# A change to a kernel

A Trainium2 kernel in raw Bass. Each change is traced through the code before it is run; then its result is given, and at the end why.

## The inputs

The reference program's inputs, by name, type and shape:

~~~text
x: float32 [8, 256, 256]
ctx_1024: float32 [8, 256, 256]
mask_1x1xSxS2_ik0: int32 [1, 1, 256, 256]
L0_attn_Wq: float32 [256, 256]
L0_attn_bq: float32 [256]
L0_attn_Wk: float32 [256, 256]
L0_attn_bk: float32 [256]
L0_attn_Wv: float32 [256, 256]
L0_attn_bv: float32 [256]
L0_attn_Wo: float32 [256, 256]
L0_attn_bo: float32 [256]
L0_xattn_Wv: float32 [256, 256]
L0_xattn_bv: float32 [256]
L0_xattn_Wk: float32 [256, 256]
L0_xattn_bk: float32 [256]
L0_xattn_Wq: float32 [256, 256]
L0_xattn_bq: float32 [256]
L0_xattn_Wo: float32 [256, 256]
L0_xattn_bo: float32 [256]
L0_ffn_Wg: float32 [256, 8]
L0_ffn_W1: float32 [8, 256, 1024]
L0_ffn_b1: float32 [8, 1024]
L0_ffn_W2: float32 [8, 1024, 256]
L0_ffn_b2: float32 [8, 256]
~~~

## The kernel

This version passes the check below. Parts that the changes do not touch are left out, as marked.

~~~python
from contextlib import ExitStack
from functools import partial
import concourse.bass as bass
from concourse import mybir
F32 = mybir.dt.float32
F32R = mybir.dt.float32r
BF16 = mybir.dt.bfloat16
I32 = mybir.dt.int32
U32 = mybir.dt.uint32
ALU = mybir.AluOpType
ACT = mybir.ActivationFunctionType
AX = mybir.AxisListType
P = 128
NB = 8
S = 256
D = 256
KT = D // P
H = 16
HD = D // H
NE = 8
FF = 1024
FT = FF // P
TT = NB * S // P
# ... lines 24 to 29 stand in the diff
CHUNK = 2
# ... lines 31 to 36 stand in the diff
    def __init__(self, j, u):
        self.j, self.u = j, u
        self.v = 2 * j + u
        self.p = u
    def back(self, k):
        n = self.u - k
        return Step(self.j + n // 2, n % 2)
    def inside(self, count):
        return not isinstance(self.v, int) or 0 <= self.v < count
def pipeline(eng, count, lag, body, first=2, ahead=0):
# ... lines 47 to 54 left out
def wait_count(eng, sem, count, apart):
    if apart is not None and not isinstance(count, int):
# ... lines 57 to 64 left out
    def at(self, inst):
        inst.then_inc(self.sem, self.unit)
    def wait(self, eng, step, k=None, apart=None):
        if isinstance(step.v, int) and step.v < 0:
            return
        n = self.per if k is None else k + 1
        wait_count(eng, self.sem, step.j * (2 * self.per * self.unit) + (step.u * self.per + n) * self.unit, apart)
# ... lines 72 to 74 left out
    def at(self, inst, step):
        inst.then_inc(self.sems[step.p], 16)
    def wait(self, eng, step, apart=None):
        if isinstance(step.v, int) and step.v < 0:
            return
        wait_count(eng, self.sems[step.p], step.j * (16 * self.per) + 16 * self.per, apart)
# ... lines 81 to 83 left out
class Core:
    def __init__(self, nc, t, out, ctx):
        self.nc, self.t, self.out, self.ctx = nc, t, out, ctx
        self.e, self.m, self.hi, self.lo = {}, {}, {}, {}
        self.xn_dram = nc.dram_tensor("xn_rows", (NB * S, D), F32).ap()
        self.choice_dram = nc.dram_tensor("choice_rows_dram", (2 * NB * S, D), F32).ap()
def sem(core, name):
    return core.ctx.enter_context(core.nc.semaphore(name))
def event(core, name, per=1):
    return Event(sem(core, name), per)
def dma_event(core, name, per=1):
    return ParityDma([sem(core, f"{name}{i}") for i in range(2)], per)
def run(core):
    nc, t = core.nc, core.t
    core.psum = [core.ctx.enter_context(nc.psum_tensor(f"bank{i}", [P, 512], F32)) for i in range(8)]
    top = nc.sbuf_usable_end
    core.base = (nc.sbuf_base + 63) // 64 * 64
    core.cursor = core.base
    core.top = top
# ... lines 103 to 105 left out
    core.attention_end = core.cursor
    core.cursor = shared_end
# ... lines 108 to 117 left out
    for name, (engine, setup, routing, finish) in programs.items():
        @engine
        def _(eng, name=name, setup=setup, routing=routing, finish=finish):
# ... lines 121 to 127 left out
def buffer(core, name, free, dt=F32, parts=P):
# ... lines 129 to 136 left out
def plan_shared(core):
    core.ident = buffer(core, "ident", [P])
    core.ones = buffer(core, "ones", [P])
    core.x2 = buffer(core, "x2", [TT, D])
    core.logits = buffer(core, "logits", [TT, NE])
    core.gate_w = buffer(core, "gate_w", [KT, NE])
    core.top8 = buffer(core, "top8", [TT, 8])
    core.idx8 = buffer(core, "idx8", [TT, 8], U32)
    core.tile_expert = buffer(core, "tile_expert", [MAX_TILES + 1], I32)
    core.tile_loads = buffer(core, "tile_loads", [MAX_TILES + 1], I32)
    core.gather_idx = buffer(core, "gather_idx", [MAX_TILES], U32)
    core.scatter_idx = buffer(core, "scatter_idx", [MAX_TILES], U32)
    core.slot_weight = buffer(core, "slot_weight", [MAX_TILES])
def plan_attention(core):
    sb = partial(buffer, core)
    core.ident_bf = sb("ident_bf", [P], BF16)
    core.neg_half = sb("neg_half", [P])
    core.ctx_in = sb("ctx_in", [KT, D])
    core.xn = sb("xn", [KT, D])
    core.xn_cross = sb("xn_cross", [KT, D])
    core.xn_ffn = sb("xn_ffn", [KT, D])
# ... lines 158 to 167 stand in the diff
    core.k_stack = [sb(f"k_stack{i}", [H // KT, S], F32R) for i in range(2)]
    core.v_aug = [sb(f"v_aug{i}", [KT, H, 32]) for i in range(2)]
    core.exp_ring = sb("exp_ring", [8, 2, S])
# ... lines 171 to 183 stand in the diff
    core.moments = sb("moments", [3, KT, 2])
    core.rstd = sb("rstd", [3, KT])
    core.minus_half = sb("minus_half", [KT])
    core.neg_ksq = sb("neg_ksq", [KT])
    core.r_den = sb("r_den", [KT])
    core.row_max = sb("row_max", [KT, H])
    core.max_hi = sb("max_hi", [S], F32R)
# ... lines 191 to 197 stand in the diff
    core.b1_cols = sb("b1_cols", [NE * FT])
    core.b2_row = sb("b2_row", [NE * D])
    core.slots_in = [sb(f"slots_in{i}", [D]) for i in range(2)]
    core.slots_t = [sb(f"slots_t{i}", [KT, P]) for i in range(2)]
    core.hid_t = [sb(f"hid_t{i}", [FT, P]) for i in range(2)]
    core.y = [sb(f"y{i}", [D]) for i in range(2)]
    core.b1_tile = [sb(f"b1_tile{i}", [FT]) for i in range(2)]
    after = core.cursor
    core.gather_now = [sb(f"gather_now{i}", [1], U32) for i in range(2)]
    core.scatter_now = [sb(f"scatter_now{i}", [1], U32) for i in range(2)]
    core.choice = sb("choice", [TT, 2])
    core.onehot = sb("onehot", [2, TT, NE])
    core.both = sb("both", [TT, NE])
    core.running = [sb(f"running{i}", [TT, NE]) for i in range(2)]
    core.slot_of = sb("slot_of", [TT, NE])
    core.picked = sb("picked", [TT, NE])
    core.slot = sb("slot", [2, TT])
    core.cmp16 = sb("cmp16", [NE, 16])
    core.tiles_of = [sb(f"tiles_of{i}", [NE]) for i in range(2)]
    core.first_slot = sb("first_slot", [NE])
    core.cmp_tiles = sb("cmp_tiles", [MAX_TILES + 1, NE - 1])
    core.expert_f = sb("expert_f", [MAX_TILES + 1])
    core.loads_f = sb("loads_f", [MAX_TILES + 1])
    core.iota_i = sb("iota_i", [P], I32)
    core.iota_f = sb("iota_f", [P])
    core.iota_p = sb("iota_p", [TT], I32)
    core.token_f = sb("token_f", [2, TT])
    core.strict = sb("strict", [P])
    core.delta = sb("delta", [TT])
    core.ex = sb("ex", [TT])
    core.one_plus = sb("one_plus", [TT])
    core.weight = sb("weight", [2, TT])
    core.slot_tile = sb("slot_tile", [2, TT])
    core.slot_row = sb("slot_row", [2, TT])
    core.own_tiles = sb("own_tiles", [NE])
    core.slot_int, core.tile_int, core.row_int = (sb(n, [2, TT], I32) for n in ("slot_int", "tile_int", "row_int"))
    core.weight_hi, core.weight_lo = sb("weight_hi", [2, TT], F32R), sb("weight_lo", [2, TT])
    tables = core.cursor
    core.row_hot = [sb(f"row_hot{j}", [TT // 2, P], F32R) for j in range(2)]
    core.tile_hot = sb("tile_hot", [TT // 2, COLS])
    core.tile_vals = [sb(f"tile_vals{j}", [TT // 2, 3, COLS], F32R) for j in range(2)]
    tables_end = core.cursor
    core.cursor = tables
    core.w1_now = [sb(f"w1_now{i}", [KT * FF]) for i in range(2)]
    core.cursor = max(core.cursor, tables_end)
    core.slot_id = sb("slot_id", [MAX_TILES])
    core.slot_tmp = sb("slot_tmp", [4, MAX_TILES])
    places = core.top // 32 * 32 - NE * PLACE * 4
    assert places >= core.cursor and places + (NE - EARLY) * PLACE * 4 >= core.attention_end
    core.cursor = places
    core.experts_w = sb("experts_w", [NE * PLACE])
    core.cursor = places
    core.choice_rows = [sb(f"choice_rows{i}", [2, CHUNK, D]) for i in range(CHUNKS)]
def make_events(core):
# ... lines 252 to 260 stand in the diff
    core.m["stacked"] = dma("m_stacked", 2)
    core.xn_stored = dma("xn_stored")
    per = dict(
# ... lines 264 to 274 stand in the diff
    )
    for n, k in per.items():
        core.e[n] = ev("e_" + n, k)
    core.r = {n: sem(core, "r_" + n) for n in
              "best vec pool act both prefix delta ex slots table idx b1_in b1_t b1_cols".split()}
    core.rows_in, core.rows_out = dma_event(core, "rows_in"), dma_event(core, "rows_out")
# ... lines 281 to 283 left out
        core.m[n] = ev("m_" + n, k)
    core.sums, core.stored = sem(core, "sums"), sem(core, "stored")
    core.choice_in = [sem(core, f"choice_in{c}") for c in range(CHUNKS)]
def loads(core, eng, dst, src, sem):
    eng.dma_start(dst, src).then_inc(sem, 16)
def x2_of(core, b):
    return core.x2[:, bass.ds(b.v * KT, KT), :]
def setup_sync(core, e):
    t, E = core.t, core.E
    x_rows = t["x"].rearrange("b (t p) d -> p (b t) d", p=P)
    for b in range(2):
# ... lines 295 to 307 stand in the diff
                               *(w[:, k, :].rearrange("p (c d i) -> p c d i", c=KT, d=HD) for w in (hi, lo))))
        else:
            pieces.append((raw, hi[:, :, :], lo[:, :, :]))
    return pieces
def setup_scalar(core, e):
    t, E = core.t, core.E
    mask = t["mask_1x1xSxS2_ik0"].rearrange("a b q k -> (a b q) k")
    loads(core, e, core.mask_int, mask.rearrange("(t p) k -> p t k", p=P), E["mask_in"])
    for (m, n), dst in core.bias_col.items():
        with core.nc.allow_non_contiguous_dma("256 bias values, one per partition"):
            for k in range(KT):
                if m == "xattn":
# ... lines 320 to 322 left out
                loads(core, e, dst[:, k:k + 1], col, E["consts_in"])
    for (m, n), dst in core.bias_row.items():
        row = t[f"L0_{m}_{n}"].rearrange("(a n) -> a n", a=1)
        loads(core, e, dst[:, :], row.partition_broadcast(P), E["consts_in"])
    loads(core, e, core.gate_w[:, :, :], t["L0_ffn_Wg"].rearrange("(k p) n -> p k n", p=P), E["consts_in"])
    e.wait_ge(E["neg_mask"], 2)
    e.activation(core.mask_k[:, :, :], core.psum[7][:, :], ACT.Copy).then_inc(E["masks_ready"], 1)
def setup_gpsimd(core, e):
    E, pool = core.E, core.E["const_pool"]
    e.memset(core.ident[:, :], 0.0).then_inc(pool, 1)
    e.wait_ge(pool, 1)
    e.affine_select(out=core.ident[:, :], in_=core.ident[:, :], compare_op=ALU.not_equal, fill=1.0,
                    base=0, pattern=[[-1, P]], channel_multiplier=1).then_inc(pool, 1)
    e.memset(core.ones[:, :], 1.0).then_inc(pool, 1)
# ... lines 337 to 339 left out
    e.tensor_copy(core.ident_bf[:, :], core.ident[:, :]).then_inc(pool, 1)
    for i in range(2):
        e.memset(core.v_aug[i][:, :, :, :], 0.0).then_inc(pool, 1)
# ... lines 343 to 348 stand in the diff
    for p in range(2):
        for r in range(2):
            row = QROWS + r
            e.dma_start(core.k_stack[p][row:row + 1, :, :].bitcast(F32),
                        core.one_rows[0:1, :].bitcast(F32).rearrange("a (o s) -> a o s", o=1)
                        .to_broadcast([1, H // KT, S])).then_inc(E["prior_pool"], 16)
    for p in range(2):
        e.memset(core.q_stack[p][:, :, :, :].bitcast(F32), 0.0).then_inc(E["stacks_zero"], 1)
def setup_vector(core, e):
    E = core.E
    e.wait_ge(E["mask_in"], 16)
    e.tensor_scalar(core.mask_q[:, :, :], core.mask_int, 0.0, MASKED, ALU.is_equal, ALU.mult)\
        .then_inc(E["neg_mask"], 1)
def setup_tensor(core, e):
    E = core.E
    e.wait_ge(E["const_pool"], 11)
    e.wait_ge(E["neg_mask"], 1)
    for kt in range(KT):
        for qt in range(KT):
            mm = e.matmul(core.psum[7][:, kt * S + qt * P:kt * S + (qt + 1) * P],
                          core.mask_q[:, qt, kt * P:(kt + 1) * P], core.ident_bf[:, :], start=True, stop=True)
    mm.then_inc(E["neg_mask"], 1)
def split_weights(core, name, e, first, count, loads_sem, loads_count):
    E, pieces = core.E, weight_pieces(core)
    if name == "scalar":
        e.wait_ge(E[loads_sem], loads_count)
    for i in range(first, first + count):
        raw, hi, lo = pieces[i]
        if name == "scalar":
            e.activation(hi, raw, ACT.Copy).then_inc(E["weights_split"], 1)
        elif name == "vector":
            e.wait_ge(E["weights_split"], i + 1)
            e.tensor_tensor(lo, raw, hi.bitcast(F32), ALU.subtract).then_inc(E["const_vec"], 1)
# ... lines 382 to 389 stand in the diff
        if b.inside(NB):
            fn(core, name, eng, b, it, *args)
    if name == "sync" and isinstance(it.v, int) and it.v == 1:
        for x in range(EARLY):
# ... lines 394 to 406 stand in the diff
        loads(core, eng, core.x2[:, 2 * KT:, :], rows[:, 2 * KT:, :], core.E["x_rest"])
    at(1, st_scores, 2)
    at(2, st_heads_transposed)
# ... lines 410 to 419 left out
    at(0, st_rbf_out)
    at(1, st_scores, 6)
    at(2, st_moments, 2)
# ... lines 423 to 433 stand in the diff
    at(0, st_project, "ck")
    at(0, st_cross_value)
    at(2, st_router_transpose)
# ... lines 437 to 439 left out
    at(0, st_project, "cq")
# ... lines 441 to 444 left out
    if name == "vector" and isinstance(it.v, int) and it.v == NB:
        core.e["gate"].wait(eng, it.back(2))
# ... lines 447 to 457 left out
def st_moments(core, name, eng, b, it, n):
    stats, eps_done, rstd_done, done = (core.e[f"ln{n}{x}"] for x in ("_stats", "_eps", "_rstd", ""))
    if name == "vector":
        src = core.x1[:, :, :] if n == 1 else x2_of(core, b)
        if n == 0:
            if isinstance(b.v, int) and b.v < 2:
                eng.wait_ge(core.E[f"x_first{b.v}"], 16)
            else:
                eng.wait_ge(core.E["x_rest"], 16)
        elif n == 1:
            core.e["x1"].wait(eng, b, apart=core.apart)
        else:
            core.e["x2"].wait(eng, b, apart=core.apart)
# ... lines 471 to 475 left out
    elif name == "gpsimd":
        stats.wait(eng, b, apart=core.apart)
        eps_done.at(eng.tensor_scalar(core.rstd[:, n, :], core.moments[:, n, :, 1], EPS, None, ALU.add))
        eps_done.wait(eng, b)
        rstd_done.at(eng.tensor_tensor(core.rstd[:, n, :], core.rstd[:, n, :], core.minus_half[:, :], ALU.pow))
def st_normalise(core, name, eng, b, it, n):
    rstd_done, done = core.e[f"ln{n}_rstd"], core.e[f"ln{n}"]
    if name == "vector":
        src = core.x1[:, :, :] if n == 1 else x2_of(core, b)
        dst = (core.xn, core.xn_cross, core.xn_ffn)[n]
        rstd_done.wait(eng, b)
        if n == 0:
            core.e["p_xnT"].wait(eng, b.back(1))
        elif n == 1:
            core.e["p_xcT"].wait(eng, b.back(1))
        else:
            core.e["p_xfT"].wait(eng, b.back(1))
            core.xn_stored.wait(eng, b.back(1))
        for t in range(KT):
            done.at(eng.tensor_scalar(dst[:, t, :], src[:, t, :], core.moments[:, n, t, 0:1],
# ... lines 496 to 502 stand in the diff
        core.e["p_ctxT"].wait(eng, b.back(1), apart=core.apart)
        rows = core.t["ctx_1024"].rearrange("b (t p) d -> b p t d", p=P)
        core.ctx_loaded.at(eng.dma_start(core.ctx_in[:, :, :], rows[b.v]), b)
    elif name == "sync" and n == 2:
        done.wait(eng, b, apart=core.apart)
        rows = core.xn_dram.rearrange("(b t p) d -> b p t d", p=P, t=KT)
        core.xn_stored.at(eng.dma_start(rows[b.v], core.xn_ffn[:, :, :]), b)
def st_transpose(core, name, eng, b, it, which):
# ... lines 511 to 514 left out
    done, hi, lo = (core.e[x] for x in (f"p_{which}", f"{which}_hi", f"{which}_lo"))
    ps = core.psum[bank]
    if name == "tensor":
        if which == "xnT":
            if b.back(3).inside(NB):
# ... lines 520 to 524 left out
        elif which == "ctxT":
            core.e["e1"].wait(eng, b, 1)
        elif which == "xcT":
            if b.back(2).inside(NB):
                core.e["xfT"].wait(eng, b.back(2), 0)
# ... lines 530 to 536 stand in the diff
            {"xnT": core.e["ln0"], "hT": core.e["headsN"], "xcT": core.e["ln1"]}[which].wait(eng, b)
        for c in range(KT):
            for t in range(KT):
                mm = eng.transpose(ps[:, c * S + t * P:c * S + (t + 1) * P], src[:, t, c * P:(c + 1) * P],
                                   core.ident[:, :])
        done.at(mm)
    elif name == "scalar":
        done.wait(eng, b)
        if which == "xnT":
            core.e["p_cq"].wait(eng, b.back(1), 0)
        elif which == "hT":
            if b.back(-1).inside(NB):
# ... lines 549 to 551 left out
        elif which == "ctxT":
            if b.back(2).inside(NB):
                core.e["p_y2"].wait(eng, b.back(2), 0)
# ... lines 555 to 561 stand in the diff
        if which == "xnT":
            core.e["p_cq"].wait(eng, b.back(1), 0)
        elif which == "hT":
            if b.back(-1).inside(NB):
# ... lines 566 to 568 left out
        elif which == "ctxT":
            if b.back(2).inside(NB):
                core.e["p_y2"].wait(eng, b.back(2), 0)
# ... lines 572 to 578 stand in the diff
    terms = [(lh, rh) for (lh, _), (rh, _) in zip(left, right)]
    terms += [(lh, rl) for (lh, _), (_, rl) in zip(left, right)]
    terms += [(ll, rh) for (_, ll), (rh, _) in zip(left, right)]
    for i, (a, b) in enumerate(terms):
        mm = eng.matmul(out, a, b, start=start and i == 0, stop=stop and i == len(terms) - 1,
                        skip_group_check=skip)
    return mm
def st_project(core, name, eng, b, it, which):
    m, n, bank, tr = {
        "q": ("attn", "q", 0, 0), "k": ("attn", "k", 1, 0),
        "ck": ("xattn", "k", 2, 1), "cq": ("xattn", "q", 1, 0),
    }[which]
    hi, lo = core.hi[which], core.lo[which]
    done, rounded, split = (core.e[x] for x in (f"p_{which}", f"{which}_hi", f"{which}_split"))
    bias = core.bias_col[m, "b" + n]
    source = {"q": core.e["xnT_lo"], "k": core.e["xnT_lo"], "ck": core.e["ctxT_lo"], "cq": core.e["xcT_lo"]}[which]
    ps = core.psum[bank]
    if name == "tensor":
# ... lines 597 to 600 left out
        elif which == "cq":
            core.e["cv"].wait(eng, b, 1)
        elif which == "ck":
            core.e["ctxT_lo"].wait(eng, b, 0)
        source.wait(eng, b)
        w_hi, w_lo = core.w[m, "W" + n]
# ... lines 607 to 612 left out
    elif name == "scalar":
        done.wait(eng, b)
        if which in ("q", "k"):
            core.e["p_s1"].wait(eng, b.back(1))
# ... lines 617 to 620 left out
        for c in range(KT):
            rounded.at(eng.activation(hi[:, c, :], ps[:, c * S:(c + 1) * S], ACT.Identity,
                                      bias=bias[:, c:c + 1]))
        if which in ("q", "k"):
            if which == "k":
                core.e["p_ksq"].wait(eng, b.back(1))
# ... lines 627 to 629 left out
    elif name == "gpsimd" and which == "q":
        core.e["q_square"].wait(eng, b)
        core.e["q_norm"].at(eng.tensor_tensor(core.q_sq[:, 0, :], core.q_sq[:, 0, :], core.q_sq[:, 1, :], ALU.add))
    elif name == "vector":
        if which == "q":
            core.e["q_square"].wait(eng, b)
        elif which == "k":
            core.e["k_square"].wait(eng, b)
        else:
            rounded.wait(eng, b)
        for c in range(KT):
            split.at(eng.scalar_tensor_tensor(lo[:, c, :], ps[:, c * S:(c + 1) * S], bias[:, c:c + 1],
                                              hi[:, c, :].bitcast(F32), ALU.add, ALU.subtract))
    elif name == "sync" and which in ("ck", "cq"):
        split.wait(eng, b, apart=core.apart)
        core.e["t_tile"].wait(eng, b.back(2), apart=core.apart)
        if which == "cq" and isinstance(b.v, int) and b.v < 2:
            eng.wait_ge(core.E["stacks_zero"], b.v + 1)
        for r in range(3):
            for c in range(KT):
                rows = slice((3 * c + r) * HD, (3 * c + r + 1) * HD)
                if which == "cq":
                    part = (hi, hi, lo)[r]
                    core.q_stacked.at(eng.dma_start(core.q_stack[b.p][rows, c, :, :].bitcast(F32),
                                                    part[:, c, :].bitcast(F32)), b)
                else:
                    part = (hi, lo, hi)[r]
                    core.k_stacked.at(eng.dma_start(core.k_stack[b.p][rows, :, :].bitcast(F32),
                                                    part[:, c, :].bitcast(F32)), b)
def st_value(core, name, eng, b, it):
# ... lines 660 to 686 stand in the diff
        if b.back(2).inside(NB):
            core.e["headsN"].wait(eng, b.back(2), 0)
        else:
            core.e["q_square"].wait(eng, b, 1)
            core.e["q_split"].wait(eng, b, 1)
        core.e["k_square"].wait(eng, b)
        for kt in range(KT):
            for c in range(KT):
                mm = eng.matmul(ps[:, kt:kt + 1], core.k_sq[:, c, kt * P:(kt + 1) * P], core.ones[:, 0:1],
                                start=c == 0, stop=c == KT - 1)
        core.e["p_ksq"].at(mm)
    elif name == "vector":
        core.e["p_ksq"].wait(eng, b)
        core.e["e1"].wait(eng, b.back(1))
        core.e["ksq"].at(eng.tensor_scalar(core.neg_ksq[:, :], ps[:, 0:KT], -1.0, None, ALU.mult))
# ... lines 702 to 708 stand in the diff
        for kt in range(KT):
            out = ps[:, kt * S:(kt + 1) * S]
            eng.matmul(out, core.neg_half[:, :], core.q_sq[:, 0, :], start=True, stop=False)
            rows = slice(kt * P, (kt + 1) * P)
            mm = split_product(
                eng, out, [(core.hi["k"][:, c, rows], core.lo["k"][:, c, rows]) for c in range(KT)],
                [(core.hi["q"][:, c, :], core.lo["q"][:, c, :]) for c in range(KT)], start=False)
        core.e["p_s1"].at(mm)
    elif name == "scalar":
        core.e["p_s1"].wait(eng, b)
# ... lines 719 to 730 stand in the diff
def st_rbf_split(core, name, eng, b, it):
    if name == "vector":
        core.e["p_hi"].wait(eng, b)
# ... lines 734 to 740 stand in the diff
        else:
            core.e["k_square"].wait(eng, b, 1)
# ... lines 743 to 796 stand in the diff
        core.e["resid1"].at(eng.tensor_tensor(x2_of(core, b), core.x1[:, :, :], bias, ALU.add))
# ... lines 798 to 804 stand in the diff
            mm = split_product(
                eng, ps[:, t * D:(t + 1) * D],
                [(core.tr_hi[1][:, c, rows], core.tr_lo[1][:, c, rows]) for c in range(KT)],
                [(w_hi[:, c, :], w_lo[:, c, :]) for c in range(KT)])
        core.e["p_cv"].at(mm)
    elif name == "vector":
        core.e["p_cv"].wait(eng, b)
        core.e["av"].wait(eng, b.back(2))
        for t in range(KT):
            core.e["cv"].at(eng.tensor_tensor(
                core.v_aug[b.p][:, t, :, 0:HD], ps[:, t * D:(t + 1) * D].rearrange("p (h d) -> p h d", h=H),
                core.bias_row["xattn", "bv"][:, :].rearrange("p (h d) -> p h d", h=H), ALU.add))
def st_scores(core, name, eng, b, it, i):
    q_stack, k_stack = core.q_stack[b.p], core.k_stack[b.p]
    for c in range(KT):
        n = 2 * i + c
        ps = core.psum[3 + n % 4]
        if name == "tensor":
# ... lines 823 to 831 left out
            for qt in range(KT):
                mm = eng.matmul(ps[:, qt * S:(qt + 1) * S], q_stack[0:QROWS, c, i, qt * P:(qt + 1) * P],
# ... lines 834 to 840 left out
            core.e["maxed"].at(eng.tensor_reduce(core.row_max[:, :, h], ps[:, :].rearrange("p (t k) -> p t k", t=KT),
                                                 AX.X, ALU.max))
def st_maxima(core, name, eng, b, it):
# ... lines 844 to 850 stand in the diff
        for qt in range(KT):
            mm = eng.transpose(ps[0:H, qt * P:(qt + 1) * P], core.row_max[:, qt, :], core.ident[:, :])
        core.e["p_max"].at(mm)
    elif name == "scalar":
        core.e["p_max"].wait(eng, b)
        core.m["stacked"].wait(eng, b.back(1))
        core.e["m_hi"].at(eng.activation(core.max_hi[0:H, :], ps[0:H, 0:S], ACT.Copy, scale=-1.0))
    elif name == "vector":
        core.e["m_hi"].wait(eng, b)
        core.e["m_lo"].at(eng.scalar_tensor_tensor(core.max_lo[0:H, :], ps[0:H, 0:S], -1.0,
                                                   core.max_hi[0:H, :].bitcast(F32), ALU.mult, ALU.subtract))
    elif name == "sync":
        for r, part in enumerate((core.max_hi, core.max_lo)):
# ... lines 864 to 867 left out
            row = QROWS + r
            core.m["stacked"].at(eng.dma_start(core.q_stack[b.p][row:row + 1, :, :, :].bitcast(F32),
                                               part[0:H, :].bitcast(F32)), b)
def st_exps(core, name, eng, b, it, i):
    rows = QROWS + 2
    for c in range(KT):
        n = 2 * i + c
        ps = core.psum[3 + n % 4]
# ... lines 876 to 898 left out
    ps = core.psum[7]
# ... lines 900 to 907 left out
        for kt in range(KT):
# ... lines 909 to 919 left out
def st_heads_transposed(core, name, eng, b, it):
    for qt in range(KT):
        ps = core.psum[qt]
        if name == "tensor":
            if qt == 0:
                if b.back(-2).inside(NB):
                    core.e["q_square"].wait(eng, b.back(-2), 1)
                    core.e["q_split"].wait(eng, b.back(-2), 1)
# ... lines 928 to 931 left out
            elif qt == 1:
                if b.back(-2).inside(NB):
                    core.e["k_square"].wait(eng, b.back(-2), 1)
                    core.e["k_split"].wait(eng, b.back(-2), 1)
# ... lines 936 to 944 left out
        elif name == "vector":
            core.e["p_headsT"].wait(eng, b, qt)
            view = ps[:, :].rearrange("p (h d) -> p h d", h=H)
            core.e["r_heads"].at(eng.reciprocal(core.r_heads[:, qt, :], view[:, :, HD]))
            core.e["r_heads"].wait(eng, b, qt)
# ... lines 950 to 954 left out
def st_output(core, name, eng, b, it):
    ps = core.psum[0]
    if name == "tensor":
        if b.back(-2).inside(NB):
            core.e["ksq"].wait(eng, b.back(-2), 0)
# ... lines 960 to 962 left out
        w_hi, w_lo = core.w["xattn", "Wo"]
        for t in range(KT):
            rows = slice(t * P, (t + 1) * P)
# ... lines 966 to 973 left out
        core.e["x2"].at(eng.tensor_tensor(x2_of(core, b), ps[:, :].rearrange("p (t n) -> p t n", t=KT),
                                       x2_of(core, b), ALU.add))
def st_router_transpose(core, name, eng, b, it):
    ps = core.psum[0]
    if name == "tensor":
        if b.back(-1).inside(NB):
            core.e["m_lo"].wait(eng, b.back(-1), 0)
        else:
            core.e["x2"].wait(eng, b, 0)
# ... lines 983 to 993 left out
    ps = core.psum[2]
# ... lines 995 to 1017 left out
def routing_sync(core, e):
    t, r = core.t, core.r
    for x in range(NE):
        rows = t["L0_ffn_b1"][NE - 1 - x].rearrange("(f p) -> f p", p=P)
        e.dma_start(core.b1_rows[x * FT:(x + 1) * FT, :], rows).then_inc(r["b1_in"], 16)
    for x in range(NE):
        row = t["L0_ffn_b2"][NE - 1 - x:NE - x, :]
        loads(core, e, core.b2_row[:, x * D:(x + 1) * D], row.partition_broadcast(P), core.E["experts_b"])
    for x in range(EARLY, NE):
        e.wait_ge(core.E["experts_in"], 32 * x)
# ... lines 1028 to 1030 left out
    for n, part in (("W1", place[:, 0:KT * FF]), ("W2", place[:, KT * FF:])):
# ... lines 1032 to 1034 left out
def routing_gpsimd(core, e):
# ... lines 1036 to 1042 left out
    e.tensor_scalar(core.token_f[:, 1, :], core.token_f[:, 0, :], float(NB * S), None, ALU.add).then_inc(pool, 1)
    e.affine_select(out=core.strict[:, :], in_=core.ones[:, :], compare_op=ALU.is_gt, fill=0.0, base=0,
                    pattern=[[1, P]], channel_multiplier=-1).then_inc(pool, 1)
def routing_scalar(core, e):
    e.wait_ge(core.r["delta"], 1)
    e.activation(core.ex[:, :], core.delta[:, :], ACT.Exp).then_inc(core.r["ex"], 1)
def routing_tensor(core, e):
# ... lines 1050 to 1054 left out
    e.matmul(core.psum[1][:, 0:TT * NE], core.ones[:, :], flat, start=True, stop=True).then_inc(r["prefix"], 1)
    e.wait_ge(r["b1_in"], 16 * NE)
    n = NE * FT
    e.transpose(core.psum[3][:, 0:n], core.b1_rows[0:n, :], core.ident[0:n, 0:n]).then_inc(r["b1_t"], 1)
# ... lines 1059 to 1073 left out
def routing_vector(core, e):
# ... lines 1075 to 1190 left out
    e.tensor_copy(core.b1_cols[:, :], core.psum[3][:, 0:NE * FT]).then_inc(r["b1_cols"], 1)
# ... lines 1192 to 1207 left out
    e.wait_ge(core.E["experts_b"], 16 * NE)
def experts(core, name, eng, it):
    def at(lag, fn):
        b = it.back(lag)
        if b.inside(MAX_TILES):
            fn(core, name, eng, b)
# ... lines 1214 to 1226 left out
    core.rows_in.wait(eng, b.back(2), apart=core.apart)
# ... lines 1228 to 1234 left out
    core.rows_out.wait(eng, b.back(2), apart=core.apart)
# ... lines 1236 to 1239 left out
        core.choice_dram, bass.IndirectOffsetOnAxis(ap=core.scatter_now[b.p][:, :], axis=0),
        core.y[b.p][:, :], None, bounds_check=2 * NB * S - 1, oob_is_err=False), b)
def ex_rows_t(core, name, eng, b):
    ps = core.psum[0]
# ... lines 1244 to 1254 left out
def ex_weights(core, name, eng, b):
    if name == "vector":
        x = expert_of(core, eng, b)
        loads_due = eng.value_load(core.tile_loads[0:1, bass.ds(b.v, 1)], min_val=32 * EARLY, max_val=32 * NE)
        eng.wait_ge(core.E["experts_in"], loads_due)
        core.m["hid"].wait(eng, b.back(2))
        core.m["w1"].at(eng.tensor_copy(core.w1_now[b.p][:, :], core.experts_w[:, bass.ds(x * PLACE, KT * FF)]))
def ex_hidden(core, name, eng, b):
    half_tiles = FT // 2
    banks = [core.psum[1 + 2 * b.p + half] for half in range(2)]
# ... lines 1265 to 1294 left out
    ps = core.psum[5 + b.p]
# ... lines 1296 to 1319 left out
def finish_sync(core, e):
# ... lines 1321 to 1323 left out
    rows = core.choice_dram.rearrange("(j t p) d -> p j t d", j=2, p=P)
    out = core.out.rearrange("b (t p) d -> p (b t) d", p=P)
    for c in range(CHUNKS):
        tiles = slice(c * CHUNK, (c + 1) * CHUNK)
        for j in range(2):
            e.dma_start(core.choice_rows[c][:, j, :, :], rows[:, j, tiles, :]).then_inc(core.choice_in[c], 16)
    for c in range(CHUNKS):
        tiles = slice(c * CHUNK, (c + 1) * CHUNK)
        e.wait_ge(core.sums, 2 * (c + 1))
        e.dma_start(out[:, tiles, :], core.x2[:, tiles, :]).then_inc(core.stored, 16)
    e.wait_ge(core.stored, 16 * CHUNKS)
def finish_vector(core, e):
    for c in range(CHUNKS):
        rows = core.x2[:, c * CHUNK:(c + 1) * CHUNK, :]
        for j in range(2):
# ... lines 1339 to 1342 left out
            e.tensor_tensor(rows, rows, core.choice_rows[c][:, j, :, :], ALU.add).then_inc(core.sums, 1)
# ... lines 1344 to 1358 left out
~~~

## The check

Each version is built for the chip and then run in the instruction-level simulator with its race detector on. The run must end, and the outputs must be finite and agree with the reference within bounds. A version can fail by a data race, a semaphore race, a deadlock, NaN or inf, wrong values, a read of memory that it has not written, or a refusal by the build. The simulator fills memory that was never written with NaN and refuses most reads of bytes that still belong to an earlier tile.

## Change 1, to the kernel above

~~~diff
--- before.py
+++ after.py
@@ -24,6 +24,7 @@
 EPS = 1e-5
 MASKED = -(2.0 ** 120)
 WEIGHTS = [(m, n) for m in ("attn", "xattn") for n in ("Wq", "Wk", "Wv", "Wo")]
+SPLIT_WEIGHTS = [w for w in WEIGHTS if w not in (("attn", "Wv"), ("attn", "Wo"))]
 ATT_LAG = 2
 MOE_LAG = 4
 PLACE = KT * FF + FT * D
@@ -31,6 +32,7 @@
 CHUNKS = NB * S // P // CHUNK
 EARLY = 1
 QROWS = 2 * 3 * HD
+VCOLS = D + 2
 MAX_TILES = (2 * NB * S + NE * (P - 1)) // P
 COLS = (MAX_TILES + 1) // 2 * 2
 class Step:
@@ -158,10 +160,11 @@
     core.x1 = sb("x1", [KT, D])
     core.tr_hi = [sb(f"tr_hi{i}", [KT, S], F32R) for i in range(2)]
     core.tr_lo = [sb(f"tr_lo{i}", [KT, S], F32R) for i in range(2)]
-    core.full = [sb(f"full{i}", [KT, S]) for i in range(2)]
-    for n in ("q", "k", "v", "cq", "ck", "p"):
+    core.full = sb("full", [KT, S])
+    for n in ("q", "k", "cq", "ck", "p"):
         core.hi[n] = sb(n + "_hi", [KT, S], F32R)
         core.lo[n] = sb(n + "_lo", [KT, S], F32R)
+    core.hi["v"], core.lo["v"] = sb("v_hi", [KT, VCOLS], F32R), sb("v_lo", [KT, VCOLS], F32R)
     core.q_sq, core.k_sq = sb("q_sq", [KT, S]), sb("k_sq", [KT, S])
     core.prob = sb("prob", [KT, S])
     core.q_stack = [sb(f"q_stack{i}", [KT, H // KT, S], F32R) for i in range(2)]
@@ -171,13 +174,13 @@
     core.heads_t = sb("heads_t", [4, S])
     core.heads = sb("heads", [KT, D])
     core.w = {}
-    for n in ("Wq", "Wk", "Wv", "Wo"):
-        for m in ("attn", "xattn"):
-            core.w[m, n] = (sb(f"{m}{n}h", [KT, D], F32R), sb(f"{m}{n}l", [KT, D], F32R))
+    for m, n in SPLIT_WEIGHTS + [("attn", "Wvo")]:
+        core.w[m, n] = (sb(f"{m}{n}h", [KT, D], F32R), sb(f"{m}{n}l", [KT, D], F32R))
+    core.value_bias = sb("value_bias", [KT, P])
     core.bias_row = {k: sb("bias_" + "_".join(k), [D])
-                     for k in (("attn", "bv"), ("attn", "bo"), ("xattn", "bv"), ("xattn", "bo"))}
+                     for k in (("attn", "bo"), ("xattn", "bv"), ("xattn", "bo"))}
     core.bias_col = {k: sb("bias_" + "_".join(k), [KT])
-                     for k in (("attn", "bq"), ("attn", "bk"), ("xattn", "bq"), ("xattn", "bk"))}
+                     for k in (("attn", "bq"), ("attn", "bk"), ("attn", "bv"), ("xattn", "bq"), ("xattn", "bk"))}
     core.mask_q = sb("mask_q", [KT, S], BF16)
     core.mask_k = sb("mask_k", [KT, S], BF16)
     core.stats = sb("stats", [3, KT, 6])
@@ -191,7 +194,7 @@
     core.max_lo = sb("max_lo", [S], F32R)
     core.r_heads = sb("r_heads", [KT, H])
     core.one_rows = sb("one_rows", [S], F32R, parts=1)
-    core.mask_int = core.full[0][:, :, :].bitcast(I32)
+    core.mask_int = core.full[:, :, :].bitcast(I32)
 def plan_experts(core):
     sb = partial(buffer, core)
     core.b1_rows = sb("b1_rows", [P])
@@ -252,9 +255,10 @@
     ev = partial(event, core)
     dma = partial(dma_event, core)
     E = core.E = {}
-    for n in "x_first0 x_first1 x_rest consts_in weights weights_rest mask_in experts_in experts_b".split():
+    for n in "x_first0 x_first1 x_rest consts_in weights weights_value weights_rest mask_in experts_in experts_b".split():
         E[n] = sem(core, n)
-    for n in "const_pool const_vec weights_split masks_ready neg_mask prior_pool stacks_zero".split():
+    for n in ("const_pool const_vec weights_split masks_ready neg_mask prior_pool stacks_zero "
+              "value_ones value_bias value_t value_t_copied value_product value_hi value_lo output_bias").split():
         E[n] = sem(core, n)
     core.ctx_loaded = dma("ctx_loaded")
     core.q_stacked, core.k_stacked = dma("q_stacked", 6), dma("k_stacked", 6)
@@ -264,11 +268,11 @@
         ln0_stats=4, ln0_eps=1, ln0_rstd=1, ln0=2, ln1_stats=4, ln1_eps=1, ln1_rstd=1, ln1=2,
         ln2_stats=4, ln2_eps=1, ln2_rstd=1, ln2=2,
         xb=1, resid1=1,
-        p_xnT=1, p_q=1, p_k=1, p_v=1, p_ksq=1, p_s1=1, p_o=1, p_den=1, p_y=1, p_xcT=1, p_cq=1,
+        p_xnT=1, p_q=1, p_k=1, p_v=1, p_ksq=1, p_s1=1, p_o=2, p_xcT=1, p_cq=1,
         p_ctxT=1, p_ck=1, p_cv=1, p_max=1, p_headsT=2, p_hT=1, p_y2=1, p_xfT=1, p_gate=1,
         s_tile=16, t_tile=16, av=4,
-        xnT_hi=1, xnT_lo=1, q_hi=2, k_hi=2, v_full=1, q_square=2, q_norm=1, k_square=2,
-        q_split=2, k_split=2, v_hi=1, v_split=1, ksq=1, e1=2, e2=1, p_hi=1, p_split=1, oT_hi=1, oT_lo=1, den=1, x1=2,
+        xnT_hi=1, xnT_lo=1, q_hi=2, k_hi=2, q_square=2, q_norm=1, k_square=2,
+        q_split=2, k_split=2, v_hi=1, v_split=1, ksq=1, e1=2, e2=1, p_hi=1, p_split=1, den=2, x1=2,
         xcT_hi=1, xcT_lo=1, cq_hi=2, cq_split=2, ctxT_hi=1, ctxT_lo=1, ck_hi=2, ck_split=2,
         cv=2, maxed=16, m_hi=1, m_lo=1, exp=16, av_out=2, r_heads=2, headsN=2, hT_hi=1, hT_lo=1,
         x2=1, xfT=1, gate=1,
@@ -295,13 +299,13 @@
         loads(core, e, core.x2[:, b * KT:(b + 1) * KT, :], x_rows[:, b * KT:(b + 1) * KT, :], E[f"x_first{b}"])
     for i, (m, n) in enumerate(WEIGHTS):
         loads(core, e, raw_weight(core, i), t[f"L0_{m}_{n}"].rearrange("(k p) n -> p k n", p=P),
-                   E["weights" if i < 3 else "weights_rest"])
+                   E["weights" if i < 2 else "weights_value" if i < 4 else "weights_rest"])
 def raw_weight(core, i):
     return core.exp_ring[:, i, :, :]
 def weight_pieces(core):
     pieces = []
-    for i, key in enumerate(WEIGHTS):
-        raw, (hi, lo) = raw_weight(core, i), core.w[key]
+    for key in SPLIT_WEIGHTS:
+        raw, (hi, lo) = raw_weight(core, WEIGHTS.index(key)), core.w[key]
         if key in (("xattn", "Wq"), ("xattn", "Wk")):
             for k in range(KT):
                 pieces.append((raw[:, k, :].rearrange("p (i c d) -> p c d i", c=KT, d=HD),
@@ -343,6 +347,8 @@
     e.wait_ge(pool, 8)
     for i in range(2):
         e.memset(core.v_aug[i][:, :, :, HD:HD + 1], 1.0).then_inc(pool, 1)
+    for part, value in ((core.hi["v"], 1.0), (core.lo["v"], 0.0)):
+        e.memset(part[:, :, D:].bitcast(F32), value).then_inc(E["value_ones"], 1)
     e.wait_ge(pool, 3)
     e.tensor_copy(core.one_rows[:, :], core.ones[0:1, 0:1].to_broadcast([1, S])).then_inc(pool, 1)
     e.wait_ge(pool, 11)
@@ -382,8 +388,49 @@
     if name == "tensor" and first == 0:
         e.wait_ge(E["const_vec"], count)
         e.wait_ge(E["prior_pool"], 64)
+        e.wait_ge(E["value_ones"], 2)
         e.wait_ge(E["masks_ready"], 1)
-        e.wait_ge(E["consts_in"], 16 * 13)
+        e.wait_ge(E["consts_in"], 16 * 14)
+def combine_values(core, name, e):
+    E = core.E
+    raw_v, raw_o = (raw_weight(core, WEIGHTS.index(("attn", n))) for n in ("Wv", "Wo"))
+    value_t = core.heads_t[:, 0:KT, :]
+    hi, lo = core.w["attn", "Wvo"]
+    if name == "tensor":
+        e.wait_ge(E["weights_value"], 32)
+        for m in range(KT):
+            for k in range(KT):
+                mm = e.transpose(core.psum[7][:, m * D + k * P:m * D + (k + 1) * P], raw_v[:, k, m * P:(m + 1) * P],
+                                 core.ident[:, :])
+        mm.then_inc(E["value_t"], 1)
+        e.wait_ge(E["value_bias"], KT)
+        for m in range(KT):
+            mm = e.matmul(core.psum[4][:, 0:D], core.value_bias[:, m, :], raw_o[:, m, :],
+                          start=m == 0, stop=m == KT - 1)
+        e.wait_ge(E["value_t_copied"], 1)
+        for k in range(KT):
+            for m in range(KT):
+                mm = e.matmul(core.psum[3][:, k * D:(k + 1) * D], value_t[:, m, k * P:(k + 1) * P], raw_o[:, m, :],
+                              start=m == 0, stop=m == KT - 1)
+        mm.then_inc(E["value_product"], 1)
+        e.wait_ge(E["value_lo"], 1)
+    elif name == "scalar":
+        e.wait_ge(E["value_t"], 1)
+        e.activation(value_t, core.psum[7][:, :], ACT.Copy).then_inc(E["value_t_copied"], 1)
+        e.wait_ge(E["value_product"], 1)
+        e.activation(hi[:, :, :], core.psum[3][:, :], ACT.Copy).then_inc(E["value_hi"], 1)
+    elif name == "vector":
+        e.wait_ge(E["consts_in"], 16 * 14)
+        for m in range(KT):
+            e.tensor_scalar(core.value_bias[:, m, :], core.ones[:, :], core.bias_col["attn", "bv"][:, m:m + 1],
+                            None, ALU.mult).then_inc(E["value_bias"], 1)
+        e.wait_ge(E["value_hi"], 1)
+        e.tensor_tensor(lo[:, :, :], core.psum[3][:, :], hi[:, :, :].bitcast(F32), ALU.subtract)\
+            .then_inc(E["value_lo"], 1)
+        row = core.bias_row["attn", "bo"]
+        e.tensor_tensor(row[:, :], core.psum[4][:, 0:D], row[:, :], ALU.add).then_inc(E["output_bias"], 1)
+    elif name == "gpsimd":
+        e.wait_ge(E["output_bias"], 1)
 def attention(core, name, eng, it):
     def at(lag, fn, *args):
         b = it.back(lag)
@@ -394,13 +441,14 @@
             load_expert(core, eng, x, core.E["experts_in"])
     starting = isinstance(it.v, int) and it.v == 0
     if starting:
-        split_weights(core, name, eng, 0, 3, "weights", 16 * 3)
+        split_weights(core, name, eng, 0, 2, "weights", 16 * 2)
     at(1, st_scores, 0)
     at(0, st_project, "q")
     at(1, st_scores, 1)
     at(0, st_project, "k")
     if starting:
-        split_weights(core, name, eng, 3, len(weight_pieces(core)) - 3, "weights_rest", 16 * 5)
+        combine_values(core, name, eng)
+        split_weights(core, name, eng, 2, len(weight_pieces(core)) - 2, "weights_rest", 16 * 4)
     if starting and name == "sync":
         core.e["p_q"].wait(eng, it)
         rows = core.t["x"].rearrange("b (t p) d -> p (b t) d", p=P)
@@ -423,11 +471,7 @@
     at(1, st_scores, 7)
     if starting and name == "tensor":
         eng.wait_ge(core.E["const_vec"], len(weight_pieces(core)))
-    if name != "gpsimd":
-        at(0, st_self_output)
     at(0, st_moments, 1)
-    if name == "gpsimd":
-        at(0, st_self_output)
     at(2, st_normalise, 2)
     at(1, st_maxima)
     at(0, st_normalise, 1)
@@ -496,7 +540,6 @@
                                       core.rstd[:, n, t:t + 1], ALU.subtract, ALU.mult))
     elif name == "gpsimd" and n == 0:
         bias = core.bias_row["attn", "bo"][:, :].rearrange("p (o n) -> p o n", o=1).to_broadcast([P, KT, D])
-        eng.wait_ge(core.E["consts_in"], 16 * 13)
         done.wait(eng, b)
         core.e["xb"].at(eng.tensor_tensor(x2_of(core, b), x2_of(core, b), bias, ALU.add))
     elif name == "sync" and n == 0:
@@ -530,7 +573,7 @@
             elif b.back(1).inside(NB):
                 core.e["m_lo"].wait(eng, b.back(1), 0)
             else:
-                core.e["den"].wait(eng, b, 0)
+                core.e["x1"].wait(eng, b, 1)
         if which == "ctxT":
             core.ctx_loaded.wait(eng, b)
         else:
@@ -555,7 +598,7 @@
             else:
                 core.e["p_cv"].wait(eng, b.back(1), 0)
         elif which == "xcT":
-            core.e["p_y"].wait(eng, b, 0)
+            core.e["p_v"].wait(eng, b, 0)
         hi.at(eng.activation(core.tr_hi[res][:, :, :], ps[:, :], ACT.Copy))
     elif name == "vector":
         hi.wait(eng, b)
@@ -572,7 +615,7 @@
             else:
                 core.e["p_cv"].wait(eng, b.back(1), 0)
         elif which == "xcT":
-            core.e["p_y"].wait(eng, b, 0)
+            core.e["p_v"].wait(eng, b, 0)
         lo.at(eng.tensor_tensor(core.tr_lo[res][:, :, :], ps[:, :], core.tr_hi[res][:, :, :].bitcast(F32),
                                 ALU.subtract))
 def split_product(eng, out, left, right, skip=False, start=True, stop=True):
@@ -660,27 +703,22 @@
     ps = core.psum[2]
     if name == "tensor":
         core.e["xnT_lo"].wait(eng, b, 0)
-        w_hi, w_lo = core.w["attn", "Wv"]
+        w_hi, w_lo = core.w["attn", "Wvo"]
         for t in range(KT):
             mm = split_product(
                 eng, ps[:, t * D:(t + 1) * D],
                 [(core.tr_hi[0][:, k, t * P:(t + 1) * P], core.tr_lo[0][:, k, t * P:(t + 1) * P]) for k in range(KT)],
                 [(w_hi[:, k, :], w_lo[:, k, :]) for k in range(KT)])
         core.e["p_v"].at(mm)
+    elif name == "scalar":
+        core.e["p_v"].wait(eng, b)
+        core.e["p_o"].wait(eng, b.back(1))
+        core.e["v_hi"].at(eng.activation(core.hi["v"][:, :, 0:D], ps[:, :].rearrange("p (t n) -> p t n", t=KT),
+                                         ACT.Copy))
     elif name == "vector":
-        core.e["p_v"].wait(eng, b)
-        core.e["v_split"].wait(eng, b.back(1))
-        bias = core.bias_row["attn", "bv"][:, :].rearrange("p (o n) -> p o n", o=1).to_broadcast([P, KT, D])
-        core.e["v_full"].at(eng.tensor_tensor(core.full[0][:, :, :], ps[:, :].rearrange("p (t n) -> p t n", t=KT),
-                                           bias, ALU.add))
-    elif name == "scalar":
-        core.e["v_full"].wait(eng, b)
-        core.e["p_o"].wait(eng, b.back(1))
-        core.e["v_hi"].at(eng.activation(core.hi["v"][:, :, :], core.full[0][:, :, :], ACT.Copy))
-    elif name == "gpsimd":
         core.e["v_hi"].wait(eng, b)
-        core.e["v_split"].at(eng.tensor_tensor(core.lo["v"][:, :, :], core.full[0][:, :, :],
-                                               core.hi["v"][:, :, :].bitcast(F32), ALU.subtract))
+        core.e["v_split"].at(eng.tensor_tensor(core.lo["v"][:, :, 0:D], ps[:, :].rearrange("p (t n) -> p t n", t=KT),
+                                               core.hi["v"][:, :, 0:D].bitcast(F32), ALU.subtract))
 def st_key_norms(core, name, eng, b, it):
     ps = core.psum[0]
     if name == "tensor":
@@ -702,7 +740,7 @@
 def st_rbf(core, name, eng, b, it):
     ps = core.psum[2]
     if name == "tensor":
-        core.e["v_full"].wait(eng, b, 0)
+        core.e["v_split"].wait(eng, b, 0)
         core.e["q_split"].wait(eng, b)
         core.e["k_split"].wait(eng, b)
         core.e["q_norm"].wait(eng, b)
@@ -719,12 +757,11 @@
         core.e["ksq"].wait(eng, b)
         core.e["e2"].wait(eng, b.back(1))
         for kt in range(KT):
-            core.e["e1"].at(eng.activation(core.full[1][:, kt, :], ps[:, kt * S:(kt + 1) * S], ACT.Exp,
+            core.e["e1"].at(eng.activation(core.full[:, kt, :], ps[:, kt * S:(kt + 1) * S], ACT.Exp,
                                         bias=core.neg_ksq[:, kt:kt + 1], scale=2.0))
         core.e["e1"].wait(eng, b)
-        core.e["p_den"].wait(eng, b.back(1))
         core.e["p_split"].wait(eng, b.back(1))
-        core.e["e2"].at(eng.activation(core.prob[:, :, :], core.full[1][:, :, :], ACT.Exp))
+        core.e["e2"].at(eng.activation(core.prob[:, :, :], core.full[:, :, :], ACT.Exp))
         core.e["e2"].wait(eng, b)
         core.e["p_o"].wait(eng, b.back(1))
         core.e["p_hi"].at(eng.activation(core.hi["p"][:, :, :], core.prob[:, :, :], ACT.Copy))
@@ -734,7 +771,7 @@
         core.e["p_split"].at(eng.tensor_tensor(core.lo["p"][:, :, :], core.prob[:, :, :],
                                                core.hi["p"][:, :, :].bitcast(F32), ALU.subtract))
 def st_rbf_out(core, name, eng, b, it):
-    ps, den = core.psum[1], core.psum[0]
+    banks = (core.psum[1], core.psum[0])
     if name == "tensor":
         if b.back(2).inside(NB):
             core.e["hT_lo"].wait(eng, b.back(2), 0)
@@ -743,54 +780,27 @@
             core.e["k_split"].wait(eng, b, 1)
         core.e["v_split"].wait(eng, b)
         core.e["p_split"].wait(eng, b)
-        for c in range(KT):
-            cols = slice(c * P, (c + 1) * P)
+        for qt in range(KT):
+            if qt == 1:
+                if b.back(2).inside(NB):
+                    core.e["x2"].wait(eng, b.back(2), 0)
+                else:
+                    core.e["ksq"].wait(eng, b, 0)
+            rows = slice(qt * P, (qt + 1) * P)
             mm = split_product(
-                eng, ps[:, c * S:(c + 1) * S],
-                [(core.hi["v"][:, kt, cols], core.lo["v"][:, kt, cols]) for kt in range(KT)],
-                [(core.hi["p"][:, kt, :], core.lo["p"][:, kt, :]) for kt in range(KT)])
-        core.e["p_o"].at(mm)
-        if b.back(2).inside(NB):
-            core.e["x2"].wait(eng, b.back(2), 0)
-        else:
-            core.e["ksq"].wait(eng, b, 0)
-        for qt in range(KT):
-            for kt in range(KT):
-                mm = eng.matmul(den[:, qt:qt + 1], core.prob[:, kt, qt * P:(qt + 1) * P], core.ones[:, 0:1],
-                                start=kt == 0, stop=kt == KT - 1)
-        core.e["p_den"].at(mm)
-    elif name == "scalar":
-        core.e["p_o"].wait(eng, b)
-        core.e["p_v"].wait(eng, b, 0)
-        core.e["oT_hi"].at(eng.activation(core.tr_hi[0][:, :, :], ps[:, :], ACT.Copy))
+                eng, banks[qt][:, 0:VCOLS],
+                [(core.hi["p"][:, kt, rows], core.lo["p"][:, kt, rows]) for kt in range(KT)],
+                [(core.hi["v"][:, kt, :], core.lo["v"][:, kt, :]) for kt in range(KT)])
+            core.e["p_o"].at(mm)
     elif name == "vector":
-        core.e["oT_hi"].wait(eng, b)
-        core.e["oT_lo"].at(eng.tensor_tensor(core.tr_lo[0][:, :, :], ps[:, :], core.tr_hi[0][:, :, :].bitcast(F32),
-                                          ALU.subtract))
-        core.e["p_den"].wait(eng, b)
-        core.e["den"].at(eng.reciprocal(core.r_den[:, :], den[:, 0:KT]))
-def st_self_output(core, name, eng, b, it):
-    ps = core.psum[1]
-    if name == "tensor":
-        core.e["oT_lo"].wait(eng, b, 0)
-        core.e["oT_lo"].wait(eng, b)
-        w_hi, w_lo = core.w["attn", "Wo"]
-        for t in range(KT):
-            rows = slice(t * P, (t + 1) * P)
-            mm = split_product(
-                eng, ps[:, t * D:(t + 1) * D],
-                [(core.tr_hi[0][:, c, rows], core.tr_lo[0][:, c, rows]) for c in range(KT)],
-                [(w_hi[:, c, :], w_lo[:, c, :]) for c in range(KT)])
-        core.e["p_y"].at(mm)
-    elif name == "vector":
-        core.e["p_y"].wait(eng, b)
-        core.e["den"].wait(eng, b)
         core.e["xb"].wait(eng, b)
         core.e["resid1"].wait(eng, b.back(1))
-        for t in range(KT):
-            core.e["x1"].at(eng.scalar_tensor_tensor(core.x1[:, t, :], ps[:, t * D:(t + 1) * D],
-                                                  core.r_den[:, t:t + 1], x2_of(core, b)[:, t, :],
-                                                  ALU.mult, ALU.add))
+        for qt in range(KT):
+            core.e["p_o"].wait(eng, b, qt)
+            core.e["den"].at(eng.reciprocal(core.r_den[:, qt:qt + 1], banks[qt][:, D:D + 1]))
+            core.e["den"].wait(eng, b, qt)
+            core.e["x1"].at(eng.scalar_tensor_tensor(core.x1[:, qt, :], banks[qt][:, 0:D], core.r_den[:, qt:qt + 1],
+                                                     x2_of(core, b)[:, qt, :], ALU.mult, ALU.add))
     elif name == "gpsimd":
         core.e["x1"].wait(eng, b, apart=core.apart)
         bias = core.bias_row["xattn", "bo"][:, :].rearrange("p (o n) -> p o n", o=1).to_broadcast([P, KT, D])
@@ -798,7 +808,7 @@
 def st_cross_value(core, name, eng, b, it):
     ps = core.psum[1]
     if name == "tensor":
-        core.e["x1"].wait(eng, b, 1)
+        core.e["x1"].wait(eng, b, 0)
         w_hi, w_lo = core.w["xattn", "Wv"]
         for t in range(KT):
             rows = slice(t * P, (t + 1) * P)
@@ -844,7 +854,7 @@
     ps = core.psum[0]
     if name == "tensor":
         if b.back(-1).inside(NB):
-            core.e["den"].wait(eng, b.back(-1), 0)
+            core.e["x1"].wait(eng, b.back(-1), 1)
         else:
             core.e["x2"].wait(eng, b.back(1), 0)
         core.e["maxed"].wait(eng, b)
~~~

### Trace

1. Hunks in order.
- Constants: `SPLIT_WEIGHTS` (six weights), `VCOLS` = 258.
- Buffers: one `full`; `hi["v"]`, `lo["v"]` are [KT, 258] F32R; new `Wvo` pair and `value_bias`; `bv` moves from `bias_row` to `bias_col`; `mask_int` aliases `full`.
- Semaphores: nine new; `p_o` = 2, `den` = 2; `p_den`, `p_y`, `v_full`, `oT_hi`, `oT_lo` go.
- Loads: weights 0-1 on `weights`, 2-3 on `weights_value`, 4-7 on `weights_rest`; pieces follow `SPLIT_WEIGHTS`.
- GpSimd memsets columns 256:258 of the v pair; TensorE waits `value_ones` 2 and `consts_in` 224.
- `combine_values`: banks 7, 4, 3, `heads_t[0:2]`, `bias_row["attn","bo"]` rewritten in place.
- `attention`: split counts; `st_self_output` removed. `st_normalise`: GpSimd's `consts_in` wait removed.
- Waits renamed in `st_transpose`, `st_rbf`, `st_cross_value`, `st_maxima`.
- `st_value` and `st_rbf_out` rewritten on banks 2, 1 and 0.

2. Counts. `consts_in` after the change: five `bias_col` entries × 2 DMAs = 10, three rows, `gate_w`: 14. Before: 8 + 4 + 1 = 13, which matches the old constant. The `xattn` branch (lines 320-322) is left out; `bv` is an `attn` key. `weights` gets two DMAs (32), `weights_value` two (32), `weights_rest` four (64); each wait asks for the full total. Pieces: 1 + 1 + 2 + 2 + 1 + 1 = 8. The second split runs i = 2..7, with `weights_split` waits 3..8, and `const_vec` ends at 8 = `len(weight_pieces(core))`. All agree.

3. New memsets. Do they race with a reader? They increment `value_ones`, so the `pool` counts 3, 8, 11 stay. `part[:, :, D:]` covers columns 256-257; ScalarE and VectorE later write only 0:256, which are other bytes. The only reader is TensorE in `st_rbf_out`, after `e.wait_ge(E["value_ones"], 2)`. A row is 1032 bytes, a multiple of 4. The view is `.bitcast(F32)`, so the memset writes fp32 1.0 and 0.0.

4. `combine_values`, TensorE, trip 0.
- Bank 7: four fp32 transposes at columns 0, 128, 256, 384. Its earlier reader is the `mask_k` copy; TensorE passed `masks_ready` 1 in the first split. ScalarE reads after `value_t` 1. Later TensorE writes to bank 7 follow `value_t_copied` 1.
- `value_t[p, m, k*128+j]` = Wv[k*128+j, m*128+p]. The product into bank 3 gives out[i, n] = Σ Wv[k*128+i, c]·Wo[c, n], laid out [p, k, n] as other weights are. Group k = 0 stops before k = 1 starts, so the second `start` clears bits only and leaves columns 0:256 intact (the Trainium skill page "PSUM — Partial Sum Buffer").
- Bank 4: `value_bias[p, m, j]` = bv[m*128+p], so every output row is bv·Wo. The wait `value_bias` 2 covers both VectorE writes. `ones` was written before `const_pool` 11, which precedes `p_q` and thus `q_square`, which VectorE has passed.
- In `attention`, banks 3 and 4 are otherwise score banks; `at(1, st_scores, ...)` has b = -1 on trip 0 and is skipped.

5. Do the readers of banks 3 and 4 collide? ScalarE reads bank 3 after `value_product` 1; VectorE reads it after `value_hi` 1, so the two are serial. The bank 4 matmuls carry no increment, but `value_product` sits on a later matmul, and matmuls complete in program order according to the Trainium skill page "TensorE: Matmul & The Clock Gate". VectorE's bank 4 read follows `value_hi`. The next write to bank 4 is `st_scores` on trip 1. TensorE waited only `value_lo`, one instruction earlier than this read. The chain is `output_bias` 1, GpSimd's wait, its later `rstd_done` for ln1 of batch 0, `ln1`, and TensorE's wait in `xcT` on trip 0. That orders it. `value_product` protects `exp_ring` slots 2, 3 and `heads_t` against later writers.

6. GpSimd's removed `consts_in` wait. The `xb` add reads `bias_row["attn","bo"]`. If batch 0's n = 0 normalise came before `e.wait_ge(E["output_bias"], 1)`, it would read the row unordered with the DMA and the VectorE rewrite. `xnT` of batch b waits `ln0` of b and precedes `st_project "q"`, so the VectorE branch for batch 0 is emitted before `combine_values` or in a prologue. Where the GpSimd branch is called stands in left-out lines (410-419, 437-457); the printed start of `attention` shows no GpSimd `xb` before `combine_values`. The `xattn` `bo` read in `st_rbf_out` follows `output_bias`, which implies `consts_in` 224.

7. `st_value`, batches 0, 3, 7. ScalarE writes `hi["v"]` after `p_v` of b and `p_o` of b-1 in full: for b = 3, `back(1)` is j = 1, u = 0, count 4 + 2 = 6; for b = 0 skipped; for b = 7, j = 3, u = 0, count 14. VectorE's earlier read of `hi["v"]` (`v_split` b-1) precedes `p_o` b-1. VectorE reads bank 2 after `v_hi`, one PSUM input only, and `st_rbf` overwrites bank 2 after `v_split`. `lo["v"]` is written after `v_hi`, hence after `p_o` b-1.

8. `st_rbf_out`. Output [128, 258] fits one bank, K = 128 keys, M = 128 queries, N even. Six terms per qt; column 256 gives Σ(hi + lo) of p, the denominator. Rows of p sum to one after scaling, so folding bv·Wo into `bo` is exact. Bank 1 keeps its old waits; bank 0 keeps `x2` of b-2 or `ksq`. VectorE for b = 3 waits `p_o` 7 then 8 and `den` 7 then 8. It reads bank 1 while TensorE writes bank 0. `x1` is written after `resid1` b-1; `r_den` of b follows the `x1` reads of b-1 through `resid1`.

9. Removed blocks and their waits.
- `p_den` guarded `prob` against TensorE, which no longer reads it; `p_split` and `p_o` of b-1 cover VectorE and ScalarE.
- `p_y` became `p_v` for `tr_hi[0]`; the last reader is now the value product, after q and k.
- `den` became `x1` k = 1, the last reader of bank 0; `st_cross_value` waits `x1` k = 0, the last reader of bank 1.
- GpSimd's `resid1` now comes from `at(0, st_rbf_out)`. It waits `x1`, which waits `xb` of b; `xb` must be earlier on GpSimd, and its call is left out. `at(2, st_moments, 2)` follows and needs no batch b result.
- `full` is first written by `e1`, after `masks_ready`, so after the `mask_int` read.

10. Space shrinks: one `full`, four weight halves and one row go (11 KiB); a `Wvo` pair and `value_bias` come (5 KiB).

11. No printed line shows a certain fault. The open points are the position of GpSimd's `xb` for batch 0 and the builder's acceptance of N = 258 in F32R. The riskiest new access is the in-place rewrite of `bias_row["attn","bo"]` from bank 4, read by GpSimd; `e.wait_ge(E["output_bias"], 1)` closes it provided `xb` follows. The version is expected to pass.

Verdict before the run: it passes the check (chance of passing: 62 in 100).

### Result

The version failed with a data race.

~~~text
RaceCondition: Single-core race (core 0)
READ(bias_attn_bo_112) without proper synchronization with prior op WRITE(bias_attn_bo_112) that updates consts_in to 176, but this READ only waited on consts_in >= 0. The prior op is SDMA packets on HWDGE queue of Activation (qActDynamicHW) engines 0,1,2,3,4,5,6,7,8,9,10,11,12,13,14,15 (#11 on engine 0).
Prior Instruction I-1054 : ACT DMACopy out=[dt.float32@bias_attn_bo_112_set:[[256, 128], [1, 256]]] in=[dt.float32@L0_attn_bo_set:[[0, 128], [1, 256]]] queue=qActDynamicHW mode=Copy oob_is_err=True cce_op=AluOpType.bypass single_packet=False ant_dge_precooked=True  update:S[consts_in]+=16
Current Instruction I-584 :  PL TensorTensor wait:S[e_ln0]>=2 out=[dt.float32@x2_51_set:[[4096, 128], [1, 512]]] in=[dt.float32@x2_51_set:[[4096, 128], [1, 512]], dt.float32@bias_attn_bo_112_set:[[256, 128], [0, 2], [1, 256]]] op=AluOpType.add  update:S[e_xb]++1
~~~

## Trying a fix

Step 6 left this open. I-584, `xb` on `x2_51`, waits only `e_ln0` 2 and reads `bias_attn_bo_112`, loaded by I-1054 (`consts_in` 176), so the batch 0 add likely precedes the `combine_values` wait. The add itself must wait for `output_bias` 1, which covers load and rewrite.

~~~diff
--- before.py
+++ after.py
@@ -541,4 +541,5 @@
     elif name == "gpsimd" and n == 0:
         bias = core.bias_row["attn", "bo"][:, :].rearrange("p (o n) -> p o n", o=1).to_broadcast([P, KT, D])
+        eng.wait_ge(core.E["output_bias"], 1)
         done.wait(eng, b)
         core.e["xb"].at(eng.tensor_tensor(x2_of(core, b), x2_of(core, b), bias, ALU.add))
~~~

VectorE increments `output_bias` after `consts_in` 224 and the rewrite, so every `xb` add then follows both. The new risk is a cycle: GpSimd now stops before `combine_values`, and a left-out prologue could need its later work first. The printed path to `output_bias` uses no `q_norm` or `xb`, so a deadlock is unlikely. A second fault, such as another ordering, may still have been hidden. Chance of passing: 77 in 100.

The patched version passed the check.

The run confirms that the race was the only fault the check finds; nothing was run on a chip. The patch cures it: batch 0's `xb` add now follows the load and the rewrite. GpSimd gives up passing this add before `output_bias`, as it must. The call that emits batch 0's add is left out, but the message bears out its place: had GpSimd passed the `output_bias` wait before this add, the add would have been ordered after the load. The wait left in `combine_values` now looks redundant.

## Why change 1 failed

A read of bytes that a DMA or another engine wrote needs a wait that reaches every such writer; the message states this for the load, and the rewrite is a second writer. Before the change, `eng.wait_ge(core.E["consts_in"], 16 * 13)` in `st_normalise` ordered the add after the load.

A chip would be harmed too (not run): batch 0 could add a row that has not landed, or `bo` without the bv·Wo term.

The trace in hindsight. Step 6 posed the right hazard and then let it go: "the printed start of `attention` shows no GpSimd `xb` before `combine_values`". It took that absence from `attention` for a later position.

The same step had already placed VectorE's branch for batch 0 "before `combine_values` or in a prologue". The opening of `attention` is printed without a gap up to `combine_values` and holds no `st_normalise`, so that call precedes trip 0. The GpSimd add is a branch of the same function, so it most likely comes from the same call, ahead of the new wait. The call site is left out, but this inference needed only printed lines.

Step 11 named this access as riskiest, yet forecast a pass on the untested condition "provided `xb` follows". The pass of the patched version bears out the counts in steps 2 and 7.

To carry over. When a change removes a wait in front of a read and puts its replacement in another function, place both in that engine's own instruction order for batch 0, prologue included. If one branch of a stage function must run before the first trip, treat its other engines' branches as emitted there too unless a printed condition says otherwise.
